# Prologue reordering: early bias rows and their copy to the second buffer, pacing of the first weight loads, a later first g load, and the last front slot on the vector engine

A Trainium2 kernel in raw Bass, reviewed for correctness before it was run.

## The reference

~~~python
import numpy as np
import jax
import jax.numpy as jnp
def _softmax(x, axis=-1):
    return jax.nn.softmax(x, axis=axis)
def _gelu(x):
    return jax.nn.gelu(x, approximate=True)
def _silu(x):
    return jax.nn.silu(x)
def _sigmoid(x):
    return jax.nn.sigmoid(x)
def _layernorm(x, axis=-1, eps=1e-05):
    m = jnp.mean(x, axis=axis, keepdims=True)
    v = jnp.var(x, axis=axis, keepdims=True)
    return (x - m) / jnp.sqrt(v + eps)
def _scatter_add(tgt, idx, src, axis=0):
    return tgt.at[idx].add(src)
def _segment_sum(src, seg, n):
    return jax.ops.segment_sum(src, seg, n)
kernel_name = 'mk_adaln_ffn_d1_seqx_r2_bef02c'
def setup_inputs(seed: int=0):
    np.random.seed(seed)
    _w = jnp.asarray
    def _rec_inputs():
        import jax
        import jax.numpy as jnp
        _rk = jax.random.key(seed)
        x = -0.000125 + 0.9999 * jax.random.normal(jax.random.fold_in(_rk, 1), (8, 512, 2048), jnp.float32)
        _lenS = 512 - jax.random.randint(jax.random.fold_in(_rk, 7), (8,), 0, max(1, 512 // 4) + 1, jnp.int32)
        _lenS2 = 512 - jax.random.randint(jax.random.fold_in(_rk, 8), (8,), 0, max(1, 512 // 4) + 1, jnp.int32)
        itok_B_3_7 = jax.random.randint(jax.random.fold_in(_rk, 11), (8,), 3, 8, jnp.int32)
        return (x, itok_B_3_7)
    x, itok_B_3_7 = _rec_inputs()
    def _L0_cond_setup():
        import jax, jax.numpy as jnp
        import numpy as np
        RANK = 16
        ALPHA = 16.0
        SCALING = ALPHA / RANK
        N_ADAPTERS = 8
        IN_F = 2048
        OUT_F = 2048
        BATCH = 4
        SEQ = 1024
        key = jax.random.key(seed)
        kx, ka, kb, ki = jax.random.split(key, 4)
        x = jax.random.normal(kx, (BATCH, SEQ, IN_F), dtype=jnp.float32)
        A = jax.random.normal(ka, (N_ADAPTERS, OUT_F, RANK), dtype=jnp.float32) * 0.02
        B = jax.random.normal(kb, (N_ADAPTERS, RANK, IN_F), dtype=jnp.float32) * 0.02
        adapter_ids = jax.random.randint(ki, (BATCH,), 0, N_ADAPTERS, dtype=jnp.int32)
        return {'x': x, 'A': A, 'B': B, 'adapter_ids': adapter_ids}
    _L0_cond_all = _L0_cond_setup()
    _L0_cond_in = {k: v for k, v in _L0_cond_all.items() if k in ('A', 'B')}
    del _L0_cond_all
    def _L0_ffn_setup():
        import jax, jax.numpy as jnp
        import numpy as np
        TOP_K = 2
        SCALING = 32.0 / 64.0
        key = jax.random.key(seed)
        ks = jax.random.split(key, 6)
        Bsz, S, Din, Dout, R, E = (4, 1024, 2048, 2048, 64, 16)
        x = jax.random.normal(ks[0], (Bsz, S, Din), dtype=jnp.float32)
        base_w = jax.random.normal(ks[1], (Dout, Din), dtype=jnp.float32) * 0.02
        base_b = jax.random.normal(ks[2], (Dout,), dtype=jnp.float32) * 0.02
        A = jax.random.normal(ks[3], (R, Din), dtype=jnp.float32) * (1.0 / np.sqrt(Din))
        B = jax.random.normal(ks[4], (E, Dout, R), dtype=jnp.float32) * 0.02
        router_w = jax.random.normal(ks[5], (E, Din), dtype=jnp.float32) * 0.02
        return {'x': x, 'base_w': base_w, 'base_b': base_b, 'A': A, 'B': B, 'router_w': router_w}
    _L0_ffn_all = _L0_ffn_setup()
    _L0_ffn_in = {k: v for k, v in _L0_ffn_all.items() if k in ('base_w', 'base_b', 'A', 'B', 'router_w')}
    del _L0_ffn_all
    return {'x': x, 'itok_B_3_7': itok_B_3_7, 'L0_cond_A': _L0_cond_in['A'], 'L0_cond_B': _L0_cond_in['B'], 'L0_ffn_base_w': _L0_ffn_in['base_w'], 'L0_ffn_base_b': _L0_ffn_in['base_b'], 'L0_ffn_A': _L0_ffn_in['A'], 'L0_ffn_B': _L0_ffn_in['B'], 'L0_ffn_router_w': _L0_ffn_in['router_w']}
def reference(x, itok_B_3_7, L0_cond_A, L0_cond_B, L0_ffn_base_w, L0_ffn_base_b, L0_ffn_A, L0_ffn_B, L0_ffn_router_w):
    import jax
    import jax.numpy as jnp
    def _L0_cond_ref(x, A, B, adapter_ids):
        import jax, jax.numpy as jnp
        import numpy as np
        RANK = 16
        ALPHA = 16.0
        SCALING = ALPHA / RANK
        N_ADAPTERS = 8
        IN_F = 2048
        OUT_F = 2048
        BATCH = 4
        SEQ = 1024
        B_sel = B[adapter_ids]
        A_sel = A[adapter_ids]
        Bx = jnp.einsum('bni,bri->bnr', x, B_sel)
        out = jnp.einsum('bnr,bor->bno', Bx, A_sel)
        return out * SCALING
    def _L0_ffn_ref(x, base_w, base_b, A, B, router_w):
        import jax, jax.numpy as jnp
        import numpy as np
        TOP_K = 2
        SCALING = 32.0 / 64.0
        base_out = jnp.einsum('bsi,oi->bso', x, base_w) + base_b
        res_hidden = jnp.einsum('bsi,ri->bsr', x, A)
        logits = jnp.einsum('bsi,ei->bse', x, router_w)
        probs = jax.nn.softmax(logits, axis=-1)
        topw, topi = jax.lax.top_k(probs, TOP_K)
        topw = topw / (jnp.sum(topw, axis=-1, keepdims=True) + 1e-06)
        num_experts = B.shape[0]
        combine = jnp.sum(jax.nn.one_hot(topi, num_experts, dtype=x.dtype) * topw[..., None], axis=-2)
        delta = jnp.einsum('bse,bsr,eor->bso', combine, res_hidden, B)
        return base_out + delta * SCALING
    x = x + _L0_ffn_ref(_L0_cond_ref(x, L0_cond_A, L0_cond_B, itok_B_3_7), L0_ffn_base_w, L0_ffn_base_b, L0_ffn_A, L0_ffn_B, L0_ffn_router_w)
    return x
_drawn_inputs = setup_inputs
def setup_inputs(seed=0):
    import zlib
    import numpy as np
    out = dict(_drawn_inputs(seed))
    spreads = {}
    factors = {'L0_ffn_base_b': 2.768, 'L0_ffn_A': 8.0, 'L0_ffn_B': 8.0, 'L0_ffn_router_w': 8.0}
    for name, (base, spread) in spreads.items():
        noise = np.random.default_rng([zlib.crc32(name.encode()), seed]).standard_normal(out[name].shape)
        drawn = base * np.exp(spread * noise) if base else spread * noise
        out[name] = jnp.asarray(drawn.astype(out[name].dtype))
    for name, factor in factors.items():
        out[name] = (out[name] * factor).astype(out[name].dtype)
    return out
~~~

## The kernel before

This version passed the check below.

~~~python
from contextlib import ExitStack
import concourse.bass as bass
from concourse import mybir
F32 = mybir.dt.float32
F32R = mybir.dt.float32r
I32 = mybir.dt.int32
U32 = mybir.dt.uint32
ALU = mybir.AluOpType
ACT = mybir.ActivationFunctionType
AX = mybir.AxisListType
P = 128
BANK = 512
RING = 4
def adaln_ffn(nc, x, itok, cond_A, cond_B, base_w, base_b, ffn_A, ffn_B, router_w, out):
    NB, T, D = x.shape
    NAD, _, RK = cond_A.shape
    E, O, R = ffn_B.shape
    NT = T // P
    NC = D // BANK
    KD = D // P
    KC = KD // NC
    OC = O // BANK
    EH = E // 2
    NP = E // 2
    MT = OC * NT
    assert T == BANK and NB * RK == P and 2 * R == P and EH * RK == P and D == O
    W_GROUPS = O // (NT * P)
    B_GROUPS = 2
    X_GROUP0 = W_GROUPS + B_GROUPS
    TB_S, TB_R, TB = D // P * RK, D // P * RK + 2 * RK, D // P * RK + 3 * RK
    x_v = x.rearrange("b (t p) d -> b p t d", p=P)
    out_v = out.rearrange("b (t p) d -> b p t d", p=P)
    w_v = base_w.rearrange("(g t p) d -> g p t d", t=NT, p=P)
    bexp_v = ffn_B.rearrange("e (c t p) r -> c t p e r", t=NT, p=P)
    condA_v = cond_A.rearrange("n (c p s) k -> n p c (s k)", p=P, s=KC)
    with ExitStack() as ctx:
        def sb(name, shape, dt=F32):
            return ctx.enter_context(nc.sbuf_tensor(name, shape, dt))
        def sem(name):
            return ctx.enter_context(nc.semaphore(name))
        g_dram = nc.dram_tensor("g_hilo", (2, P, O), F32, kind="Internal").ap()
        xbuf = [sb(f"xbuf{q}", [P, NT, D]) for q in range(2)]
        bexpT = sb("bexpT", [P, NP, O])
        h_r = sb("h_r", [P, 2, 2, 2, BANK], F32R)
        u_r = sb("u_r", [P, 2, 2, 2, T], F32R)
        sbx_r = sb("sbx_r", [P, 2, T], F32R)
        gm_r = sb("gm_r", [P, 2, O], F32R)
        xT = sb("xT", [P, RING, T])
        table = sb("table", [P, NB, TB])
        cur = sb("cur", [P, 2, TB])
        tmp = sb("tmp", [P, 2, T])
        bxp = tmp[:, 0, :]
        bx = sb("bx", [P, T])
        ident = sb("ident", [P, P])
        spread = sb("spread", [P, P])
        iota_e = sb("iota_e", [P, E])
        tok = sb("tok", [1, NB], I32)
        mx = sb("mx", [P, NT])
        ex = sb("ex", [P, NT, E])
        ssum = sb("ssum", [P, NT])
        rs = sb("rs", [P, NT])
        top = sb("top", [P, NT, 8])
        sel = xT[:, 0, 0:NT * 2 * E].rearrange("p (t k e) -> p t k e", t=NT, k=2)
        comb = xT[:, 1, 0:NT * E].rearrange("p (t e) -> p t e", t=NT)
        wt2 = xT[:, 1, 128:128 + 2 * NT].rearrange("p (t k) -> p t k", t=NT)
        topf = xT[:, 1, 256:256 + 2 * NT].rearrange("p (t k) -> p t k", t=NT)
        topi = xT[:, 1, 384:384 + 8 * NT].bitcast(U32).rearrange("p (t k) -> p t k", t=NT)
        combk = xT[:, 2:4, :].rearrange("p a (t e k) -> p (a t) e k", e=E, k=RK)
        flat = bexpT[:, :, :].rearrange("p a o -> p (a o)")
        def carve(at, n):
            return flat[:, at:at + n]
        condb_n = carve(0, D)
        ffna_n = carve(D, D)[0:R + E, :]
        conda_n = carve(3 * D, D).rearrange("p (b c s k) -> p b c s k", b=NB, c=NC, s=KC)
        ffnaT = carve(4 * D, KD * (R + E)).rearrange("p (j m) -> p j m", j=KD)
        sum16 = carve(5 * D, RK)
        grT = carve(7 * D, NB * P)[0:E, :].rearrange("e (b g u k) -> e b g u k", b=NB, u=2, k=RK)
        bias_n = carve(6 * D, O)
        a_r = u_r[:, :, :, :, :].rearrange("p q l h t -> p (q l h t)").rearrange("p (l j m) -> p l j m", l=2, j=KD)
        wT_r = h_r[:, :, :, :, :].rearrange("p s l h o -> p (s l h) o").rearrange("p (n l) o -> p n l o", n=RING)
        ps = ctx.enter_context(nc.psum_tensor("ps", [P, 8, BANK], F32))
        XP, HB, ACC, MISC, BXB = 0, 2, 4, 6, 7
        s_const, s_idn, s_sum, s_iota = sem("const"), sem("idn"), sem("sum16"), sem("iota")
        s_tok, s_conda, s_condb, s_small, s_bias = sem("tok"), sem("conda"), sem("condb"), sem("small"), sem("bias")
        s_load = [[sem(f"load{q}{c}") for c in range(NC)] for q in range(2)]
        s_store = [sem(f"store{c}") for c in range(OC)]
        s_gst, s_gm = sem("g_stored"), [sem("gm0"), sem("gm1")]
        s_biashi, s_biaslo = sem("bias_hi"), sem("bias_lo")
        s_ahi, s_alo = sem("a_hi"), sem("a_lo")
        s_wt, s_whi, s_wlo, s_wmm = sem("w_transposed"), sem("w_hi"), sem("w_lo"), sem("w_used")
        s_ghi, s_glo = sem("g_hi"), sem("g_lo")
        s_st, s_se = sem("small_transposed"), sem("small_copied")
        s_sm, s_grs, s_sel, s_table = sem("ga_gr"), sem("gr_copied"), sem("gr_spread"), sem("table_done")
        s_bt, s_be = sem("b_transposed"), [sem("b_even"), sem("b_odd")]
        s_cur = sem("cur")
        s_xt, s_xe, s_bxq = sem("x_transposed"), sem("xT_copied"), sem("bx_quad")
        s_bxp, s_lg, s_rep, s_bx = sem("bx_partial"), sem("logits"), sem("bx_spread"), sem("bx_copied")
        s_lm, s_exp, s_comb, s_ct = sem("logits_minus_max"), sem("exp"), sem("comb"), sem("comb_transposed")
        s_combk = sem("comb_by_k")
        s_up, s_uhi, s_ulo = sem("u_product"), sem("u_hi"), sem("u_lo")
        s_sbhi, s_sblo = sem("sb_hi"), sem("sb_lo")
        s_h, s_hhi, s_hlo = sem("h_done"), sem("h_hi"), sem("h_lo")
        s_acc, s_out = sem("tile_done"), sem("tile_added")
        s_dve, s_gate = sem("dve_chain"), sem("dve_gate")
        CREDIT = RING
        DVE_PER_FRONT = 17
        def need(eng, s, v):
            if not isinstance(v, int) or v > 0:
                eng.wait_ge(s, v)
        def f32(ap):
            return ap.bitcast(F32)
        class Batch:
            def __init__(self, half, q):
                self.half, self.q, self.n = half, q, half * 2 + q
        def batches(eng, step):
            step(Batch(0, 0), Batch(0, 1))
            with eng.Fori(0, NB // 2 - 1) as i:
                step(Batch(i, 1), Batch(i + 1, 0))
                step(Batch(i + 1, 0), Batch(i + 1, 1))
            step(Batch(NB // 2 - 1, 1), None)
        B_RING = 4 * NC * B_GROUPS // 2
        B_AT = {m: (B_RING + m,) if m < 8 else (B_RING + 2 * m - 8, B_RING + 2 * m - 7) for m in range(12)}
        H_AT = 12
        def b_bank(n):
            return n % RING if n < B_RING else HB + n % 2
        def copy_b(eng, copy, n):
            g, c, s = n // (4 * NC), n // 4 % NC, n % 4
            oc, pair = 2 * g + c // 2, 4 * (c % 2) + s
            eng.wait_ge(s_bt, n + 1)
            copy(bexpT[:, pair, oc * BANK:(oc + 1) * BANK], ps[:, b_bank(n), :]).then_inc(s_be[n % 2], 1)
        T_AT = {m: (2 * m, 2 * m + 1) for m in range(8)}
        Q_AT = {2: 0, 4: 1, 6: 2, 8: 3}
        SPREAD_AT, MAX_AT, EXP_AT, TOP_AT, COMB_AT = 9, 9, 9, 10, 11
        CT_AT = UP_AT = {13: 0, 14: 1}
        LO_AT = {14: 0, 15: 1}
        block = ctx.enter_context(nc.Block())
        @block.sync
        def _(sp):
            def load_w(g, c):
                sp.dma_start(xbuf[g % 2][:, :, c * BANK:(c + 1) * BANK],
                             w_v[g, :, :, c * BANK:(c + 1) * BANK]).then_inc(s_load[g % 2][c], 16)
            def load_b(g, c):
                q, oh, eh = g % 2, c // 2, c % 2
                for t in range(NT):
                    dst = xbuf[q][:, t, c * BANK:(c + 1) * BANK].rearrange("p (e r) -> p e r", r=R)
                    sp.dma_start(dst, bexp_v[2 * (g - W_GROUPS) + oh, t, :, eh * EH:(eh + 1) * EH, :])\
                      .then_inc(s_load[q][c], 16)
            def load_x(b, q, c):
                sp.dma_start(xbuf[q][:, :, c * BANK:(c + 1) * BANK],
                             x_v[b, :, :, c * BANK:(c + 1) * BANK]).then_inc(s_load[q][c], 16)
            sp.dma_start(ffna_n[0:R, :], ffn_A).then_inc(s_small, 16)
            sp.dma_start(ffna_n[R:R + E, :], router_w).then_inc(s_small, 16)
            for g in range(2):
                for c in range(NC):
                    load_w(g, c)
            for row in (64, 96):
                sp.dma_start(bias_n[row:row + 1, :], base_b.rearrange("(a o) -> a o", a=1)).then_inc(s_bias, 16)
            def load_gm(b, q):
                for rep in range(2):
                    for l in range(2):
                        row = (2 * rep + l) * RK
                        sp.dma_start(f32(gm_r[row:row + RK, q, :]),
                                     g_dram[l, bass.ds(b * RK, RK), :]).then_inc(s_gm[q], 16)
            for g in range(2, X_GROUP0 + 2):
                if g == X_GROUP0:
                    sp.wait_ge(s_gst, 16 * (W_GROUPS + 1))
                    load_gm(0, 0)
                for c in range(NC):
                    if g - 2 < W_GROUPS:
                        sp.wait_ge(s_wt, KD * (g - 2) + KC * (c + 1))
                    else:
                        sp.wait_ge(s_bt, 4 * NC * (g - 2 - W_GROUPS) + 4 * (c + 1))
                    if g < W_GROUPS:
                        load_w(g, c)
                    elif g < X_GROUP0:
                        load_b(g, c)
                    else:
                        load_x(g - X_GROUP0, g % 2, c)
                if g - 2 < W_GROUPS:
                    sp.wait_ge(s_glo, g - 2 + 1 + 2)
                    sp.dma_start(g_dram[:, :, (g - 2) * BANK:(g - 1) * BANK].rearrange("l p o -> p l o"),
                                 tmp[:, :, :]).then_inc(s_gst, 16)
            def step(b, f):
                if f is not None:
                    need(sp, s_acc, b.n * MT)
                    load_gm(f.n, f.q)
                for c in range(OC):
                    sp.wait_ge(s_out, b.n * MT + NT * (c + 1))
                    sp.dma_start(out_v[b.n, :, :, c * BANK:(c + 1) * BANK],
                                 xbuf[b.q][:, :, c * BANK:(c + 1) * BANK]).then_inc(s_store[c], 16)
                    if c > 0:
                        reload(b, c - 1)
                reload(b, OC - 1)
            def reload(b, c):
                if isinstance(b.n, int) and b.n + 2 >= NB:
                    return
                sp.wait_ge(s_store[c], b.n * 16 + 16)
                load_x(b.n + 2, b.q, c)
            step(Batch(0, 0), Batch(0, 1))
            with sp.Fori(0, NB // 2 - 2) as i:
                step(Batch(i, 1), Batch(i + 1, 0))
                step(Batch(i + 1, 0), Batch(i + 1, 1))
            h = NB // 2 - 2
            step(Batch(h, 1), Batch(h + 1, 0))
            step(Batch(h + 1, 0), Batch(h + 1, 1))
            step(Batch(h + 1, 1), None)
            for c in range(OC):
                sp.wait_ge(s_store[c], 16 * NB)
        @block.gpsimd
        def _(pool):
            pool.memset(ident[:, :], 0.0).then_inc(s_idn, 1)
            pool.wait_ge(s_idn, 1)
            pool.affine_select(out=ident[:, :], in_=ident[:, :], compare_op=ALU.not_equal, fill=1.0, base=0,
                               pattern=[[-1, P]], channel_multiplier=1).then_inc(s_idn, 1)
            pool.sem_inc(s_wlo, CREDIT)
            pool.sem_inc(s_wmm, CREDIT)
            pool.sem_inc(s_glo, 2)
            pool.sem_inc(s_gst, 16)
            fills = [(grT, 0.0), (table[:, :, :], 0.0), (f32(sbx_r[64:P, :, :]), 1.0), (f32(gm_r[64:P, :, :]), 0.0)]
            pool.wait_ge(s_idn, 2)
            for n, (where, value) in enumerate(fills):
                pool.memset(where, value).then_inc(s_const, 1)
                pool.wait_ge(s_const, n + 1)
            pool.iota(iota_e[:, :], [[1, E]], base=0, channel_multiplier=0,
                      allow_small_or_imprecise_dtypes=True).then_inc(s_iota, 1)
            pool.wait_ge(s_iota, 1)
            def take(f):
                pool.wait_ge(s_se, 8)
                pool.wait_ge(s_table, 3)
                need(pool, s_h, (f.n - 1) * 2 * OC)
                need(pool, s_lg, f.n - 1)
                pool.tensor_copy(cur[:, f.q, :], table[:, f.n, :]).then_inc(s_cur, 1)
            take(Batch(0, 0))
            def step(b, f):
                if f is not None:
                    take(f)
            batches(pool, step)
        @block.scalar
        def _(act):
            def copy(dst, src):
                return act.activation(dst, src, ACT.Copy)
            def by_chunk(ap):
                return ap.rearrange("p b c s k -> p (c s) b k")
            act.dma_start(tok[:, :], itok.rearrange("(a b) -> a b", a=1)).then_inc(s_tok, 16)
            act.wait_ge(s_tok, 16)
            ids = []
            for b in range(NB):
                ids.append(act.value_load(tok[0:1, b:b + 1], min_val=0, max_val=NAD - 1))
                act.dma_start(conda_n[:, b, :, :, :].rearrange("p c s k -> p c (s k)"),
                              condA_v[ids[b], :, :, :]).then_inc(s_conda, 16)
            for b in range(NB):
                act.dma_start(condb_n[b * RK:(b + 1) * RK, :], cond_B[ids[b], :, :]).then_inc(s_condb, 16)
            act.wait_ge(s_conda, 16 * NB)
            copy(a_r[:, 0, :, :].rearrange("p j (b k) -> p j b k", b=NB), by_chunk(conda_n)).then_inc(s_ahi, 1)
            with act.Fori(0, W_GROUPS // 2) as i:
                for q in range(2):
                    g = i * 2 + q
                    for j in range(KD):
                        n = g * KD + j
                        act.wait_ge(s_wt, n + 1)
                        act.wait_ge(s_wmm, n - RING + 1 + CREDIT)
                        copy(wT_r[:, j % RING, 0, :], ps[:, j % RING, :]).then_inc(s_whi, 1)
                    act.wait_ge(s_wmm, (g + 1) * KD + CREDIT)
                    act.wait_ge(s_gst, g * 16 + 16)
                    copy(tmp[:, 0, :].bitcast(F32R), ps[:, ACC + q, :]).then_inc(s_ghi, 1)
            act.wait_ge(s_bias, 32)
            act.wait_ge(s_const, 4)
            for q in range(2):
                for row in (64, 96):
                    copy(gm_r[row:row + 1, q, :], bias_n[row:row + 1, :]).then_inc(s_biashi, 1)
            for n in range(0, B_RING, 2):
                copy_b(act, copy, n)
            def h_hi(b, c):
                for h in range(2):
                    act.wait_ge(s_h, (b.n * OC + c) * 2 + h + 1)
                    if h == 0:
                        need(act, s_acc, (b.n * OC + c - 1) * NT)
                    copy(h_r[:, c % 2, 0, h, :], ps[:, HB + h, :]).then_inc(s_hhi, 1)
            def slot(f, m):
                for j in T_AT.get(m, ()):
                    n = f.n * KD + j
                    act.wait_ge(s_xt, n + 1)
                    if j % 4 == 0:
                        need(act, s_bxq, f.n * NC + j // 4)
                    if j == 0:
                        need(act, s_ct, f.n * 2)
                    copy(xT[:, j % RING, :], ps[:, XP + j % 2, :]).then_inc(s_xe, 1)
                if m == 8:
                    act.wait_ge(s_bxq, f.n * NC + NC)
                    need(act, s_ulo, f.n * 2)
                    copy(bxp, ps[:, BXB, :]).then_inc(s_bxp, 1)
                if m == EXP_AT:
                    act.wait_ge(s_lm, f.n + 1)
                    act.activation(ex[:, :, :], ex[:, :, :], ACT.Exp).then_inc(s_exp, 1)
                if m == SPREAD_AT:
                    act.wait_ge(s_rep, f.n + 1)
                    need(act, s_up, f.n * 2)
                    copy(bx[:, :], ps[:, BXB, :]).then_inc(s_bx, 1)
                    act.wait_ge(s_bx, f.n + 1)
                    need(act, s_acc, (f.n - 1) * MT)
                    copy(sbx_r[0:64, f.q, :], bx[0:64, :]).then_inc(s_sbhi, 1)
                if m == COMB_AT:
                    act.wait_ge(s_comb, f.n + 1)
                    for a in range(2):
                        copy(combk[:, 2 * a:2 * a + 2].rearrange("p t e k -> p (t e) k"),
                             comb[:, 2 * a:2 * a + 2].rearrange("p t e -> p (t e)").unsqueeze(2)
                             .to_broadcast([P, 2 * E, RK])).then_inc(s_combk, 1)
                if m in UP_AT:
                    h = UP_AT[m]
                    act.wait_ge(s_up, f.n * 2 + h + 1)
                    copy(u_r[:, f.q, 0, h, :], tmp[:, h, :]).then_inc(s_uhi, 1)
            act.wait_ge(s_gst, 16 * (W_GROUPS + 1))
            first = Batch(0, 0)
            for m in range(MT):
                slot(first, m)
                for n in B_AT.get(m, ()):
                    if n % 2 == 0:
                        copy_b(act, copy, n)
                if m == H_AT:
                    h_hi(first, 0)
            def step(b, f):
                for c in range(OC):
                    if c < OC - 1:
                        h_hi(b, c + 1)
                    elif f is not None:
                        h_hi(f, 0)
                    for t in range(NT):
                        if f is not None:
                            slot(f, c * NT + t)
            batches(act, step)
        @block.vector
        def _(dve):
            dve.wait_ge(s_idn, 2)
            dve.tensor_reduce(sum16, ident[:, :].rearrange("p (g u k) -> p u k g", u=2, k=RK)[:, 0], AX.X, ALU.add)\
               .then_inc(s_sum, 1)
            dve.wait_ge(s_sum, 1)
            dve.tensor_copy(spread[:, :].rearrange("p (g k) -> p g k", k=RK),
                            sum16.unsqueeze(1).to_broadcast([P, P // RK, RK])).then_inc(s_sum, 1)
            tb = table[:, :, 0:KD * RK].rearrange("p b (j k) -> p j b k", k=RK)
            def small_copy(n):
                dve.wait_ge(s_st, n + 1)
                bank = ps[:, n % RING, :]
                if n < 4:
                    dst, src = ffnaT[:, 4 * n:4 * n + 4, :], bank.rearrange("p (j m) -> p j m", j=4)[:, :, 0:R + E]
                else:
                    dst, src = tb[:, 4 * (n - 4):4 * (n - 3)], bank.rearrange("p (j b k) -> p j b k", j=4, b=NB)
                dve.tensor_copy(dst, src).then_inc(s_se, 1)
            for n in range(4):
                small_copy(n)
            dve.wait_ge(s_ahi, 1)
            by_b = a_r[:, :, :, :].rearrange("p l j (b k) -> p l j b k", b=NB)
            dve.tensor_tensor(by_b[:, 1], conda_n.rearrange("p b c s k -> p (c s) b k"), f32(by_b[:, 0]),
                              ALU.subtract).then_inc(s_alo, 1)
            dve.wait_ge(s_const, 4)
            dve.wait_ge(s_sm, 1)
            ga = ps[:, MISC, 0:P].rearrange("p (b k) -> p b k", b=NB)
            for n in range(2):
                dve.tensor_scalar(table[n * R:(n + 1) * R, :, TB_S + n * RK:TB_S + (n + 1) * RK],
                                  ga[0:R], 0.5, None, ALU.mult).then_inc(s_table, 1)
            for g in range(P // (2 * RK)):
                dve.tensor_copy(grT[:, :, g, 0, :], ps[R:R + E, MISC, 0:P].rearrange("p (b k) -> p b k", b=NB))\
                   .then_inc(s_grs, 1)
            with dve.Fori(0, W_GROUPS // 2) as i:
                for q in range(2):
                    g = i * 2 + q
                    for j in range(KD):
                        n = g * KD + j
                        dve.wait_ge(s_whi, n + 1)
                        dve.tensor_tensor(wT_r[:, j % RING, 1, :], ps[:, j % RING, :],
                                          f32(wT_r[:, j % RING, 0, :]), ALU.subtract).then_inc(s_wlo, 1)
                    dve.wait_ge(s_ghi, g + 1)
                    dve.tensor_tensor(tmp[:, 1, :].bitcast(F32R), ps[:, ACC + q, :], tmp[:, 0, :], ALU.subtract)\
                       .then_inc(s_glo, 1)
            for n in range(4, 8):
                small_copy(n)
            dve.wait_ge(s_sel, 1)
            dve.tensor_copy(table[:, :, TB_R:TB_R + E], ps[:, BXB, 0:NB * E].rearrange("p (b e) -> p b e", b=NB))\
               .then_inc(s_table, 1)
            dve.wait_ge(s_biashi, 4)
            for q in range(2):
                dve.tensor_tensor(gm_r[96:97, q, :], bias_n[96:97, :], f32(gm_r[96:97, q, :]), ALU.subtract)\
                   .then_inc(s_biaslo, 1)
            for n in range(1, B_RING, 2):
                copy_b(dve, dve.tensor_copy, n)
            def h_lo(b, c):
                for h in range(2):
                    dve.wait_ge(s_hhi, (b.n * OC + c) * 2 + h + 1)
                    dve.tensor_tensor(h_r[:, c % 2, 1, h, :], ps[:, HB + h, :], f32(h_r[:, c % 2, 0, h, :]),
                                      ALU.subtract).then_inc(s_hlo, 1)
            def slot(f, m):
                base = f.n * DVE_PER_FRONT
                at = {MAX_AT: 0, TOP_AT: 1, COMB_AT: 10}.get(m, 0)
                count = [at]
                def link(ins):
                    count[0] += 1
                    return ins.then_inc(s_dve, 1)
                def after(n=None):
                    dve.wait_ge(s_dve, base + (count[0] if n is None else n))
                def wide(ap):
                    return ap.unsqueeze(2).to_broadcast([P, NT, E])
                if m == MAX_AT:
                    dve.wait_ge(s_lg, f.n + 1)
                    lg = ps[:, MISC, 0:NT * E].rearrange("p (t e) -> p t e", t=NT)
                    link(dve.tensor_reduce(mx[:, :], lg, AX.X, ALU.max))
                    after()
                    dve.tensor_tensor(ex[:, :, :], lg, wide(mx[:, :]), ALU.subtract).then_inc(s_lm, 1)
                if m == TOP_AT:
                    dve.wait_ge(s_exp, f.n + 1)
                    link(dve.tensor_reduce(ssum[:, :], ex[:, :, :], AX.X, ALU.add))
                    after()
                    link(dve.reciprocal(rs[:, :], ssum[:, :]))
                    after()
                    link(dve.tensor_tensor(ex[:, :, :], ex[:, :, :], wide(rs[:, :]), ALU.mult))
                    after()
                    dve.sem_inc(s_gate, 1)
                    for t in range(NT):
                        link(dve.max(top[:, t, :], ex[:, t, :]))
                    after()
                    dve.sem_inc(s_gate, 1)
                    for t in range(NT):
                        ins = dve.max_index(topi[:, t, :], top[:, t, :], ex[:, t, :])
                        if t == NT - 1:
                            link(ins)
                    link(dve.scalar_tensor_tensor(out=rs[:, :], in0=top[:, :, 0], scalar=1e-6, in1=top[:, :, 1],
                                                  op0=ALU.add, op1=ALU.add))
                if m == COMB_AT:
                    after()
                    link(dve.reciprocal(ssum[:, :], rs[:, :]))
                    link(dve.tensor_copy(topf[:, :, :], topi[:, :, 0:2]))
                    after()
                    link(dve.tensor_tensor(wt2[:, :, :], top[:, :, 0:2],
                                           ssum[:, :].unsqueeze(2).to_broadcast([P, NT, 2]), ALU.mult))
                    iota_w = iota_e[:, :].unsqueeze(1).to_broadcast([P, NT, E])
                    for k in range(2):
                        link(dve.tensor_tensor(sel[:, :, k, :], iota_w, wide(topf[:, :, k]), ALU.is_equal))
                    after()
                    for k in range(2):
                        link(dve.tensor_tensor(sel[:, :, k, :], sel[:, :, k, :], wide(wt2[:, :, k]), ALU.mult))
                    after()
                    dve.tensor_tensor(comb[:, :, :], sel[:, :, 0, :], sel[:, :, 1, :], ALU.add).then_inc(s_comb, 1)
                    dve.wait_ge(s_sbhi, f.n + 1)
                    dve.tensor_tensor(sbx_r[32:64, f.q, :], bx[32:64, :], f32(sbx_r[32:64, f.q, :]), ALU.subtract)\
                       .then_inc(s_sblo, 1)
                if m in UP_AT:
                    h = UP_AT[m]
                    dve.wait_ge(s_ct, f.n * 2 + h + 1)
                    need(dve, s_uhi, f.n * 2 - 2 + h + 1)
                    dve.tensor_tensor(tmp[:, h, :], ps[:, (MISC, BXB)[h], :], bx[:, :], ALU.mult).then_inc(s_up, 1)
                if m in LO_AT:
                    for h in (LO_AT[m],):
                        dve.wait_ge(s_uhi, f.n * 2 + h + 1)
                        dve.tensor_tensor(u_r[:, f.q, 1, h, :], tmp[:, h, :], f32(u_r[:, f.q, 0, h, :]),
                                          ALU.subtract).then_inc(s_ulo, 1)
            first = Batch(0, 0)
            for m in range(MT):
                slot(first, m)
                for n in B_AT.get(m, ()):
                    if n % 2 == 1:
                        copy_b(dve, dve.tensor_copy, n)
                if m == H_AT:
                    h_lo(first, 0)
            def step(b, f):
                for c in range(OC):
                    if c < OC - 1:
                        h_lo(b, c + 1)
                    elif f is not None:
                        h_lo(f, 0)
                    for t in range(NT):
                        dve.wait_ge(s_acc, b.n * MT + c * NT + t + 1)
                        xs = xbuf[b.q][:, t, c * BANK:(c + 1) * BANK]
                        dve.tensor_tensor(xs, ps[:, ACC + t % 2, :], xs, ALU.add).then_inc(s_out, 1)
                        if f is not None:
                            slot(f, c * NT + t)
            batches(dve, step)
        @block.tensor
        def _(pe):
            pe.wait_ge(s_idn, 2)
            def flip(bank, at, src, n=P):
                return pe.transpose(ps[:, bank, at:at + n], src, ident[0:n, 0:n])
            def w_transposes(q, j):
                c, s = j // KC, j % KC
                for t in range(NT):
                    src = xbuf[q][:, t, c * BANK:(c + 1) * BANK].rearrange("p (m s) -> p s m", s=KC)[:, s, :]
                    ins = flip(j % RING, t * P, src)
                ins.then_inc(s_wt, 1)
            def w_products(q, g, j):
                n = g * KD + j
                pe.wait_ge(s_wlo, n + 1 + CREDIT)
                if j == 0:
                    pe.wait_ge(s_glo, g - 2 + 1 + 2)
                hi, lo = wT_r[:, j % RING, 0, :], wT_r[:, j % RING, 1, :]
                acc = ps[:, ACC + q, :]
                pe.matmul(acc, a_r[:, 0, j, :], hi, start=(j == 0), stop=False)
                pe.matmul(acc, a_r[:, 0, j, :], lo, start=False, stop=False)
                ins = pe.matmul(acc, a_r[:, 1, j, :], hi, start=False, stop=(j == KD - 1))
                ins.then_inc(s_wmm, 1)
                return ins
            pe.wait_ge(s_small, 32)
            by_s = ffna_n.rearrange("p (c m s) -> p c s m", c=NC, s=KC)
            for n in range(4):
                for j in range(4):
                    ins = flip(n, j * P, by_s[:, n, j, :], R + E)
                ins.then_inc(s_st, 1)
            pe.wait_ge(s_se, 4)
            pe.wait_ge(s_conda, 16 * NB)
            for j in range(KD):
                a_j = conda_n[:, :, j // KC, j % KC, :]
                ins = pe.matmul(ps[0:R + E, MISC, 0:P], ffnaT[:, j, :], a_j, start=(j == 0), stop=(j == KD - 1))
            ins.then_inc(s_sm, 1)
            LEAD = 3
            pe.wait_ge(s_alo, 1)
            with pe.Fori(0, W_GROUPS // 2) as i:
                for q in range(2):
                    g = i * 2 + q
                    for j in range(KD + LEAD):
                        if j < KD:
                            if j % KC == 0:
                                pe.wait_ge(s_load[q][j // KC], i * 16 + 16)
                            pe.wait_ge(s_wlo, g * KD + j - RING + 1 + CREDIT)
                            w_transposes(q, j)
                        if j >= LEAD:
                            w_products(q, g, j - LEAD)
            pe.wait_ge(s_condb, 16 * NB)
            for n in range(4, 8):
                pe.wait_ge(s_wlo, W_GROUPS * KD + CREDIT)
                for j in range(4):
                    jj = 4 * (n - 4) + j
                    ins = flip(n % RING, j * P, condb_n[:, jj * P:(jj + 1) * P])
                ins.then_inc(s_st, 1)
            pe.wait_ge(s_grs, P // (2 * RK))
            for b in range(NB):
                ins = pe.matmul(ps[:, BXB, b * E:(b + 1) * E], grT[:, b].rearrange("e g u k -> e (g u k)"),
                                ident[0:E, 0:E], start=True, stop=True)
            ins.then_inc(s_sel, 1)
            def b_transposes(n):
                g, c, s = n // (4 * NC), n // 4 % NC, n % 4
                if s == 0:
                    pe.wait_ge(s_load[g][c], 16 * (W_GROUPS // 2 + NT))
                need(pe, s_be[n % 2], (n - (RING if n < B_RING else 2)) // 2 + 1)
                for t in range(NT):
                    ins = flip(b_bank(n), t * P, xbuf[g][:, t, c * BANK + s * P:c * BANK + (s + 1) * P])
                ins.then_inc(s_bt, 1)
            pe.wait_ge(s_se, 8)
            for n in range(B_RING):
                b_transposes(n)
            def h_products(b, c):
                pe.wait_ge(s_cur, b.n + 1)
                for h in range(2):
                    need(pe, s_hlo, (b.n * OC + c - 1) * 2 + h + 1)
                    for j in range(4):
                        ins = pe.matmul(ps[32 * j:32 * j + 32, HB + h, :], cur[:, b.q, TB_S:TB_S + 2 * RK],
                                        bexpT[:, 4 * h + j, c * BANK:(c + 1) * BANK], start=True, stop=True)
                    ins.then_inc(s_h, 1)
            def tile_products(b, c, t):
                m = c * NT + t
                acc = ps[:, ACC + t % 2, :]
                if m == 0:
                    pe.wait_ge(s_ulo, b.n * 2 + 2)
                    pe.wait_ge(s_sblo, b.n + 1)
                    pe.wait_ge(s_gm[b.q], b.half * 64 + 64)
                if t == 0:
                    pe.wait_ge(s_hlo, (b.n * OC + c) * 2 + 2)
                need(pe, s_out, b.n * MT + m - 1)
                tok_t = slice(t * P, (t + 1) * P)
                for h in range(2):
                    hi, lo = h_r[:, c % 2, 0, h, :], h_r[:, c % 2, 1, h, :]
                    pe.matmul(acc, u_r[:, b.q, 0, h, tok_t], hi, start=(h == 0), stop=False)
                    pe.matmul(acc, u_r[:, b.q, 0, h, tok_t], lo, start=False, stop=False)
                    pe.matmul(acc, u_r[:, b.q, 1, h, tok_t], hi, start=False, stop=False)
                pe.matmul(acc, sbx_r[:, b.q, tok_t], gm_r[:, b.q, c * BANK:(c + 1) * BANK], start=False, stop=True)\
                  .then_inc(s_acc, 1)
            def slot(f, m):
                if m in Q_AT:
                    c = Q_AT[m]
                    pe.wait_ge(s_xe, f.n * KD + 4 * c + 4)
                    if c == 0:
                        pe.wait_ge(s_cur, f.n + 1)
                        need(pe, s_up, f.n * 2)
                    for j in range(4):
                        jj = 4 * c + j
                        w = cur[:, f.q, jj * RK:(jj + 2) * RK]
                        ins = pe.matmul(ps[32 * j:32 * j + 32, BXB, :], w, xT[:, j, :],
                                        start=(c == 0), stop=(c == NC - 1))
                    ins.then_inc(s_bxq, 1)
                for j in T_AT.get(m, ()):
                    if j % 4 == 0:
                        pe.wait_ge(s_load[f.q][j // 4], load_count(f))
                    need(pe, s_xe, f.n * KD + j - 1)
                    for t in range(NT):
                        ins = flip(XP + j % 2, t * P, xbuf[f.q][:, t, j * P:(j + 1) * P])
                    ins.then_inc(s_xt, 1)
                if m == SPREAD_AT:
                    pe.wait_ge(s_bxp, f.n + 1)
                    for t in range(NT):
                        ins = pe.matmul(ps[:, MISC, t * E:(t + 1) * E], bxp[:, t * P:(t + 1) * P],
                                        cur[:, f.q, TB_R:TB_R + E], start=True, stop=True)
                    ins.then_inc(s_lg, 1)
                    pe.matmul(ps[:, BXB, :], spread[:, :], bxp,
                              start=True, stop=True).then_inc(s_rep, 1)
                if m in CT_AT:
                    h = CT_AT[m]
                    pe.wait_ge(s_combk, f.n * 2 + 2)
                    if h == 1:
                        pe.wait_ge(s_bx, f.n + 1)
                    for t in range(NT):
                        w = combk[:, t, h * EH:(h + 1) * EH, :].rearrange("p e k -> p (e k)")
                        ins = flip((MISC, BXB)[h], t * P, w)
                    ins.then_inc(s_ct, 1)
            def load_count(f):
                return f.half * 16 + 16 * (W_GROUPS // 2 + NT + 1)
            for s in s_be:
                pe.wait_ge(s, B_RING // 2)
            pe.wait_ge(s_glo, W_GROUPS + 2)
            pe.wait_ge(s_sum, 2)
            pe.wait_ge(s_biaslo, 2)
            first = Batch(0, 0)
            for m in range(MT):
                slot(first, m)
                for n in B_AT.get(m, ()):
                    b_transposes(n)
                if m == H_AT:
                    for s in s_be:
                        pe.wait_ge(s, 2 * NC * B_GROUPS)
                    h_products(first, 0)
            def step(b, f):
                for c in range(OC):
                    if c < OC - 1:
                        h_products(b, c + 1)
                    elif f is not None:
                        h_products(f, 0)
                    for t in range(NT):
                        tile_products(b, c, t)
                        if f is not None:
                            slot(f, c * NT + t)
            batches(pe, step)
_INS = ["x", "itok_B_3_7", "L0_cond_A", "L0_cond_B", "L0_ffn_base_w", "L0_ffn_base_b", "L0_ffn_A", "L0_ffn_B",
        "L0_ffn_router_w"]
def kernel(**inputs):
    import numpy as np
    import concourse.bacc as bacc
    from concourse.bass_utils import run_bass_kernel_spmd
    nc = bacc.Bacc("TRN2", target_bir_lowering=False, num_devices=1)
    arrays, args = {}, []
    for name in _INS:
        a = np.ascontiguousarray(inputs[name])
        arrays[f"in_{name}"] = a
        args.append(nc.dram_tensor(f"in_{name}", a.shape, mybir.dt.from_np(a.dtype), kind="ExternalInput").ap())
    shape = inputs["x"].shape
    args.append(nc.dram_tensor("out_0", shape, F32, kind="ExternalOutput").ap())
    adaln_ffn(nc, *args)
    r = run_bass_kernel_spmd(nc, [arrays], core_ids=[0])
    return r.results[0]["out_0"]
~~~

## The change

The change takes the bias work out of the stretch between the weight groups and the first batch. The bias is loaded first, split into high and low rows of `gm_r` for buffer 0 while the adapter tables are still arriving, and copied to buffer 1 by one SBUF-to-SBUF DMA. The first weight loads are held back after two chunks so that the adapter DMAs get bandwidth. The first `load_gm` moves behind the first x load, and the vector engine finishes the last low half of `u_r` before the last tile add of a batch.

~~~diff
--- before.py
+++ after.py
@@ -149,21 +149,25 @@
                 sp.dma_start(xbuf[q][:, :, c * BANK:(c + 1) * BANK],
                              x_v[b, :, :, c * BANK:(c + 1) * BANK]).then_inc(s_load[q][c], 16)
             sp.dma_start(ffna_n[0:R, :], ffn_A).then_inc(s_small, 16)
             sp.dma_start(ffna_n[R:R + E, :], router_w).then_inc(s_small, 16)
+            for row in (64, 96):
+                sp.dma_start(bias_n[row:row + 1, :], base_b.rearrange("(a o) -> a o", a=1)).then_inc(s_bias, 16)
             for g in range(2):
                 for c in range(NC):
+                    if (g, c) == (0, 2):
+                        sp.wait_ge(s_conda, 16)
                     load_w(g, c)
-            for row in (64, 96):
-                sp.dma_start(bias_n[row:row + 1, :], base_b.rearrange("(a o) -> a o", a=1)).then_inc(s_bias, 16)
+            sp.wait_ge(s_biaslo, 1)
+            sp.dma_start(f32(gm_r[64:P, 1, :]), f32(gm_r[64:P, 0, :])).then_inc(s_bias, 16)
             def load_gm(b, q):
                 for rep in range(2):
                     for l in range(2):
                         row = (2 * rep + l) * RK
                         sp.dma_start(f32(gm_r[row:row + RK, q, :]),
                                      g_dram[l, bass.ds(b * RK, RK), :]).then_inc(s_gm[q], 16)
             for g in range(2, X_GROUP0 + 2):
-                if g == X_GROUP0:
+                if g == X_GROUP0 + 1:
                     sp.wait_ge(s_gst, 16 * (W_GROUPS + 1))
                     load_gm(0, 0)
                 for c in range(NC):
                     if g - 2 < W_GROUPS:
@@ -215,9 +219,9 @@
             pool.sem_inc(s_wlo, CREDIT)
             pool.sem_inc(s_wmm, CREDIT)
             pool.sem_inc(s_glo, 2)
             pool.sem_inc(s_gst, 16)
-            fills = [(grT, 0.0), (table[:, :, :], 0.0), (f32(sbx_r[64:P, :, :]), 1.0), (f32(gm_r[64:P, :, :]), 0.0)]
+            fills = [(f32(gm_r[64:P, 0, :]), 0.0), (grT, 0.0), (table[:, :, :], 0.0), (f32(sbx_r[64:P, :, :]), 1.0)]
             pool.wait_ge(s_idn, 2)
             for n, (where, value) in enumerate(fills):
                 pool.memset(where, value).then_inc(s_const, 1)
                 pool.wait_ge(s_const, n + 1)
@@ -249,8 +253,12 @@
                 act.dma_start(conda_n[:, b, :, :, :].rearrange("p c s k -> p c (s k)"),
                               condA_v[ids[b], :, :, :]).then_inc(s_conda, 16)
             for b in range(NB):
                 act.dma_start(condb_n[b * RK:(b + 1) * RK, :], cond_B[ids[b], :, :]).then_inc(s_condb, 16)
+            act.wait_ge(s_bias, 32)
+            act.wait_ge(s_const, 1)
+            for row in (64, 96):
+                copy(gm_r[row:row + 1, 0, :], bias_n[row:row + 1, :]).then_inc(s_biashi, 1)
             act.wait_ge(s_conda, 16 * NB)
             copy(a_r[:, 0, :, :].rearrange("p j (b k) -> p j b k", b=NB), by_chunk(conda_n)).then_inc(s_ahi, 1)
             with act.Fori(0, W_GROUPS // 2) as i:
                 for q in range(2):
@@ -262,13 +270,8 @@
                         copy(wT_r[:, j % RING, 0, :], ps[:, j % RING, :]).then_inc(s_whi, 1)
                     act.wait_ge(s_wmm, (g + 1) * KD + CREDIT)
                     act.wait_ge(s_gst, g * 16 + 16)
                     copy(tmp[:, 0, :].bitcast(F32R), ps[:, ACC + q, :]).then_inc(s_ghi, 1)
-            act.wait_ge(s_bias, 32)
-            act.wait_ge(s_const, 4)
-            for q in range(2):
-                for row in (64, 96):
-                    copy(gm_r[row:row + 1, q, :], bias_n[row:row + 1, :]).then_inc(s_biashi, 1)
             for n in range(0, B_RING, 2):
                 copy_b(act, copy, n)
             def h_hi(b, c):
                 for h in range(2):
@@ -346,8 +349,11 @@
                     dst, src = tb[:, 4 * (n - 4):4 * (n - 3)], bank.rearrange("p (j b k) -> p j b k", j=4, b=NB)
                 dve.tensor_copy(dst, src).then_inc(s_se, 1)
             for n in range(4):
                 small_copy(n)
+            dve.wait_ge(s_biashi, 2)
+            dve.tensor_tensor(gm_r[96:97, 0, :], bias_n[96:97, :], f32(gm_r[96:97, 0, :]), ALU.subtract)\
+               .then_inc(s_biaslo, 1)
             dve.wait_ge(s_ahi, 1)
             by_b = a_r[:, :, :, :].rearrange("p l j (b k) -> p l j b k", b=NB)
             dve.tensor_tensor(by_b[:, 1], conda_n.rearrange("p b c s k -> p (c s) b k"), f32(by_b[:, 0]),
                               ALU.subtract).then_inc(s_alo, 1)
@@ -375,12 +381,8 @@
                 small_copy(n)
             dve.wait_ge(s_sel, 1)
             dve.tensor_copy(table[:, :, TB_R:TB_R + E], ps[:, BXB, 0:NB * E].rearrange("p (b e) -> p b e", b=NB))\
                .then_inc(s_table, 1)
-            dve.wait_ge(s_biashi, 4)
-            for q in range(2):
-                dve.tensor_tensor(gm_r[96:97, q, :], bias_n[96:97, :], f32(gm_r[96:97, q, :]), ALU.subtract)\
-                   .then_inc(s_biaslo, 1)
             for n in range(1, B_RING, 2):
                 copy_b(dve, dve.tensor_copy, n)
             def h_lo(b, c):
                 for h in range(2):
@@ -465,13 +467,16 @@
                         h_lo(b, c + 1)
                     elif f is not None:
                         h_lo(f, 0)
                     for t in range(NT):
-                        dve.wait_ge(s_acc, b.n * MT + c * NT + t + 1)
+                        m = c * NT + t
+                        if f is not None and m == MT - 1:
+                            slot(f, m)
+                        dve.wait_ge(s_acc, b.n * MT + m + 1)
                         xs = xbuf[b.q][:, t, c * BANK:(c + 1) * BANK]
                         dve.tensor_tensor(xs, ps[:, ACC + t % 2, :], xs, ALU.add).then_inc(s_out, 1)
-                        if f is not None:
-                            slot(f, c * NT + t)
+                        if f is not None and m < MT - 1:
+                            slot(f, m)
             batches(dve, step)
         @block.tensor
         def _(pe):
             pe.wait_ge(s_idn, 2)
@@ -611,9 +616,9 @@
             for s in s_be:
                 pe.wait_ge(s, B_RING // 2)
             pe.wait_ge(s_glo, W_GROUPS + 2)
             pe.wait_ge(s_sum, 2)
-            pe.wait_ge(s_biaslo, 2)
+            pe.wait_ge(s_bias, 48)
             first = Batch(0, 0)
             for m in range(MT):
                 slot(first, m)
                 for n in B_AT.get(m, ()):
~~~

## The check

The check is the build for the chip, then a run in the instruction-level simulator with its race detector on. The run must end, and the outputs must be finite and agree with the reference within bounds. The ways it can end:

A. it passes
B. a data race: two accesses to the same memory (SBUF, PSUM or DRAM) that nothing orders, a PSUM bank conflict among them
C. a semaphore race: a wait that different increments can meet, or an increment or clear that is not ordered with a wait and can change what the wait sees
D. deadlock or hang: instructions wait on each other for ever, whether the build finds the cycle, the simulator stops, or the run times out
E. NaN or inf turns up in an output or on the way
F. wrong values: finite, but they differ from the reference by more than the check allows
G. a read of memory that was never written or still holds another tile's data, or an access out of bounds
H. the build refuses the kernel: no space, an operand or instruction that the hardware rules do not allow, or a check of the builder such as low-precision accumulation
I. the chip stops the program with an error

## The review, before the run

**`gm_r` rows 64 to 127, buffer 0.** Pool's memset is now the first fill, so `s_const` reaches 1 with it. ScalarE waits `s_bias` 32 and `s_const` 1, then writes rows 64 and 96 (`s_biashi` reaches 2). VectorE waits 2 and rewrites row 96 in place as the low part. SP waits `s_biaslo` 1 before the copy. The chain is closed.

**`gm_r` rows 64 to 127, buffer 1.** The DMA covers all 64 rows and 2048 columns, so the dropped memset leaves nothing unwritten. Both sides are F32 views, so there is no cast. Its +16 brings `s_bias` to 48, and PE waits 48 before the first batch. The third increment is issued only after ScalarE has passed `s_bias` 32, so 32 still means both row loads. `load_gm` writes rows 0 to 63 only.

**`bias_n`.** It lies in `bexpT` pair 6. The first overwrite there is `copy_b` with n = 6, long after both readers. It waits on `s_bt`, and PE reaches those transposes only after `s_se` 8, which VectorE raises after its bias subtract.

**ScalarE's lost wait on `s_const` 4.** The `grT`, `table` and `sbx_r` fills stay ordered. VectorE waits 4 before `s_grs`, and PE waits on `s_grs`.

**SP's new waits and deadlock.** `s_biaslo` needs four small copies (PE, `s_small`), ScalarE's two rows and Pool's first memset. None of these needs a load issued after the wait. `s_conda` comes from ScalarE's queue and needs only `s_tok`. No cycle.

**`load_gm(0, 0)` at group 7.** All four g stores are issued by the end of group 5, and the wait for 80 is kept. Group 6 needs `s_bt` up to 16, which PE reaches before the first batch. The first PE use of `s_gm[0]` is batch 0's first tile. Safe.

**VectorE slot 15 before the last add.** Slot 15 is only the `LO_AT` step for h = 1. It waits `s_uhi` at 2·f.n+2, which follows VectorE's own slot 14 and ScalarE's slot 14. PE issues its slot 14 before tile 15, and tile 15 needs only `s_out` at 16·b.n+14, already given. No cycle. It writes `u_r[:, f.q]`, whose previous reader was batch f.n−2, complete by then. `s_ulo` and `s_dve` counts are unchanged.

**Numerics.** The high and low bias rows are multiplied by the same ones as before.

**Least trusted: `sp.wait_ge(s_conda, 16)`.** ScalarE issues eight adapter DMAs, each `.then_inc(s_conda, 16)`, with no wait on `s_conda` between them. The semaphore runs to 128. A wait for 16 can be met by whichever DMA finishes first, or on hardware by a mixture of partial increments. The Trainium skill's page on DMA bandwidth and descriptors says that completion is not FIFO per issuing engine, and that two DMAs in flight on one semaphore can fill each other's count.

No data read depends on this wait, because PE and ScalarE still wait `16 * NB` before touching `conda_n`. Values and memory order are therefore unharmed. The wait itself is still ambiguous, and a detector that checks semaphores separately from data would report it.

The rest of the kernel avoids this pattern. `s_load` is split into eight semaphores and `s_store` into four. `s_small`, `s_condb` and `s_gm` are awaited only at the full total of what is in flight. `s_be` is split by incrementing engine. This is the first partial wait on a semaphore shared by DMAs in flight. It passes only if the detector treats one issuing queue's completions as ordered.

Chances: A 34%, B 4%, C 54%, D 3%, E 1%, F 1%, G 1%, H 1%, I 1%.

Forecast: C

## The result

The version failed with a semaphore race.

~~~text
SemaphoreRace: SP (I-59) waits for semaphore $105 conda >= 16, which can be met by Activation (I-473) (incremented it to 16) and also by Activation (I-557) (incremented it to 112): on hardware the wait may pass after either.
~~~

## The repair

A later version passed the same check. Against the failing version:

~~~diff
--- before.py
+++ after.py
@@ -82,6 +82,7 @@
         XP, HB, ACC, MISC, BXB = 0, 2, 4, 6, 7
         s_const, s_idn, s_sum, s_iota = sem("const"), sem("idn"), sem("sum16"), sem("iota")
         s_tok, s_conda, s_condb, s_small, s_bias = sem("tok"), sem("conda"), sem("condb"), sem("small"), sem("bias")
+        s_asked = sem("conda_asked")
         s_load = [[sem(f"load{q}{c}") for c in range(NC)] for q in range(2)]
         s_store = [sem(f"store{c}") for c in range(OC)]
         s_gst, s_gm = sem("g_stored"), [sem("gm0"), sem("gm1")]
@@ -155,7 +156,7 @@
             for g in range(2):
                 for c in range(NC):
                     if (g, c) == (0, 2):
-                        sp.wait_ge(s_conda, 16)
+                        sp.wait_ge(s_asked, 1)
                     load_w(g, c)
             sp.wait_ge(s_biaslo, 1)
             sp.dma_start(f32(gm_r[64:P, 1, :]), f32(gm_r[64:P, 0, :])).then_inc(s_bias, 16)
@@ -252,6 +253,7 @@
                 ids.append(act.value_load(tok[0:1, b:b + 1], min_val=0, max_val=NAD - 1))
                 act.dma_start(conda_n[:, b, :, :, :].rearrange("p c s k -> p c (s k)"),
                               condA_v[ids[b], :, :, :]).then_inc(s_conda, 16)
+            act.sem_inc(s_asked, 1)
             for b in range(NB):
                 act.dma_start(condb_n[b * RK:(b + 1) * RK, :], cond_B[ids[b], :, :]).then_inc(s_condb, 16)
             act.wait_ge(s_bias, 32)
~~~

## Which parts matter

Each of these was run through the same check:

- only the part of the repair at lines 85 to 85 (from `s_load = [[sem(f"load{q}{c}") for c in range(NC)] for q in range(2)]`) of the failing version: failed with a semaphore race, as before
- the repair without its part at lines 158 to 158 (from `sp.wait_ge(s_conda, 16)`) of the failing version: failed with a semaphore race, as before
- the repair without its part at lines 255 to 255 (from `for b in range(NB):`) of the failing version: deadlocked ("DeadlockException: Deadlock detected! / simulate(): machine quiescent with 6 timeline(s) still parked — deadlock: /   core 0 I-1367: parked on SemWait { wait: SyncWait { sync_type: semaphore, id: 130, ant_name: Some("w_hi"), wait_mode: sem_ge_reg, wait_value: None, wait_reg: Some("DVE_tmp_1364") }, receive_overhead_ns: 7 }")

## Why

**The fault.** The failing line is new in the change, on SP before the third weight chunk:

`if (g, c) == (0, 2):`
`    sp.wait_ge(s_conda, 16)`

The semaphore is raised on ScalarE, once per batch. Each pass of the loop issues `condA_v[ids[b], :, :, :]).then_inc(s_conda, 16)`. NB is 8, and ScalarE waits on `s_conda` nowhere between the eight DMAs. Eight transfers can therefore be in flight on one semaphore, and its total is 8 × 16 = 128.

No wait orders their completions. In the tool's count any of the eight may land first, and whichever does brings the semaphore from 0 to 16. So the wait for 16 names no particular transfer.

The tool says this. In the simulated run I-473 "incremented it to 16", the first increment. I-557 "incremented it to 112", the seventh, since 112 / 16 = 7. No wait orders I-557 behind I-473, so in the tool's count I-557 could have supplied the first 16. That all eight were issued by one engine did not save the wait.

The version before used `s_conda` only with `16 * NB`, in `act.wait_ge(s_conda, 16 * NB)` and `pe.wait_ge(s_conda, 16 * NB)`. That value needs all eight increments, so order cannot matter.

**The repair.** It has three parts: a new semaphore `s_asked`, `act.sem_inc(s_asked, 1)` after the loop that issues the adapter DMAs, and `sp.wait_ge(s_asked, 1)` in place of the old wait. The runs of parts sort them:

- The part at line 85 alone leaves the race as it was.
- The repair without the replaced wait also leaves the race. The old wait is the fault.
- The repair without the part at line 255 deadlocks. SP's `sp.wait_ge(s_asked, 1)` stands before `load_w(0, 2)`. The increment that would release it belongs in ScalarE's earlier code, before its weight loop, and is absent, so SP never issues the chunk. By reading, PE then stops at `s_load[0][2]` at j = 8, ScalarE lacks `s_wt`, and VectorE lacks `s_whi`. The one parked wait printed, on `w_hi` with a DVE register, agrees.

All three parts belong together: the replaced wait removes the race, the increment lets that wait end, and the declaration names the semaphore.

This cures the race. `s_asked` has a single increment, so only one event can meet the wait. The meaning does shift: SP now resumes when ScalarE has issued all eight adapter DMAs, where the old line meant that one had landed. For the data that is harmless, because data order still rests on the `16 * NB` waits.

The rest of the change stands untouched in the version that passed: the early bias rows, the SBUF-to-SBUF copy into `gm_r`, the later `load_gm(0, 0)`, the new fill order and VectorE's early last slot. None of it has to do with this failure.

**Not settled.** The output does not show why the tool named I-557 out of the later increments. Nor does any run show whether the new pacing costs or gains time.

## On a chip

By the code, no wrong value would follow: nothing reads `conda_n` on the strength of this wait, so only the moment at which SP issues its third weight chunk, and the timing of what follows it, would vary. The Trainium skill's page on DMA bandwidth and descriptors says that each participating DMA engine adds its own +1 and that transfers in flight can fill each other's count, so on a chip the wait could even pass before any one adapter table had fully landed. No run on a chip is shown.

## The review in hindsight

The review forecast C and named the line that the tool later named. The deciding step was to count increments behind the wait: eight DMAs "with no wait on `s_conda` between them", a total of 128, and so a wait for 16 that "can be met by whichever DMA finishes first".

It also kept two questions apart. It showed that no data depends on the wait, which argues against a data race or wrong values, and still held the wait itself to be ambiguous. Its sweep of the other semaphores, which found full totals or split semaphores elsewhere, made this line stand out.

The one weakness is the 34% left on a pass, resting on the thought that the detector might treat "one issuing queue's completions as ordered". The page it had just cited says that completion is not FIFO per issuing engine, so little supported that hope, and the result closes it.

## What to carry to other kernels

When a change adds a wait on an existing semaphore, list every increment that can be in flight at that point; where nothing orders their completions, a wait for less than their full total names no particular transfer, even when one engine issued them all. A wait meant only for pacing is held to the same rule as one that guards data. The repair gave the pacing wait its own semaphore with a single increment. Such an increment says that the DMAs were issued, not that they landed, so check that no data rests on it, and check that the increment is really issued: here the new wait without it deadlocked.
